# A change to a kernel

A Trainium2 kernel in raw Bass. Each change is traced through the code before it is run; then its result is given, and at the end why.

## The inputs

From the reference program:

~~~python
kernel_name = 'mk_conv_attn_hybrid_d2_conv_nchw128_r4_58730a'
~~~

The reference program's inputs, by name, type and shape:

~~~text
x: float32 [8, 32, 16, 16]
L0_conv_w_dw: float32 [16, 1, 5, 5]
L0_conv_ln_w: float32 [16]
L0_conv_w_off: float32 [3, 16]
L0_conv_wq: float32 [32, 32]
L0_conv_wk: float32 [32, 32]
L0_conv_wv: float32 [32, 32]
L0_conv_wo: float32 [32, 32]
L0_conv_rpe: float32 [4, 31, 31]
L1_ffn_gate_w: float32 [16, 32]
L1_ffn_gate_b: float32 [16]
L1_ffn_weight1: float32 [16, 33, 128]
L1_ffn_weight2: float32 [16, 129, 32]
~~~

## The kernel

This version passes the check below. Parts that the changes do not touch are left out, as marked.

~~~python
from contextlib import ExitStack
import numpy as np
import concourse.bass as bass
from concourse import mybir
F32 = mybir.dt.float32
BF16 = mybir.dt.bfloat16
U32 = mybir.dt.uint32
ALU = mybir.AluOpType
ACT = mybir.ActivationFunctionType
AX = mybir.AxisListType
P = 128
B, C = 8, 32
IMG = 16
M = IMG * IMG
NHALF = M // P
G = 2
GC = C // G
HG = 2
DH = C // (G * HG)
KS, STRIDE, PAD = 5, 4, 2
PADIMG = IMG + 2 * PAD
NK = IMG // STRIDE
N = NK * NK
RPE = 2 * IMG - 1
RPAD = RPE + 1
WIN = 24
NE, HID = 16, 128
E4 = P // C
EQ = NE // E4
TOPK = 8
NT = 2
B4 = B // NT
EPS = 1e-5
BUSY = [55, 0, 12, 24, 25, 20, 10, 10, 0, 30, 30, 10, 64, 20, 5, 5, 15, 10, 5]
QK_SCALE = float(DH) ** -0.5
OFFSET = 1.0 / NK * 0.5 * (IMG - 1)
SCORE_BOUND = float(C)
def columns(*widths):
    places, at = {}, 0
    for name, width in widths:
        places[name] = (at, at + width)
        at += width
    return places, at
CONST_COLS, NCONST = columns(
    ("same_b", B), ("eps", 1), ("one", 1), ("bound", 1), ("head", HG), ("ref_x", 1),
    ("ident", P), ("center", P), ("avg", P),
    ("same_b4", NT * B), ("frac_x", IMG), ("steps", 16), ("signs", 5 * 16), ("sample", 3 * N), ("rel_y", 4 * N))
CONST_CUTS = (0, CONST_COLS["ident"][0], CONST_COLS["same_b4"][0], NCONST)
WEIGHT_COLS, NWEIGHT = columns(
    ("wq", G * C), ("dw", KS * KS), ("ln_w", 1), ("w_off", 3), ("wkvo", 3 * G * C), ("rpe", G * HG * RPAD),
    ("gate_w", NE), ("gate_b", 1), ("bias1", NE), ("bias2", C))
WEIGHT_CUT = WEIGHT_COLS["wkvo"][0]
def shape_constants():
    c = np.zeros((P, NCONST), np.float32)
    def put(name, a):
        lo, hi = CONST_COLS[name]
        c[:, lo:hi] = np.broadcast_to(np.asarray(a, np.float64).reshape(len(a), -1), (P, hi - lo))
# ... lines 58 to 62 left out
    put("same_b", p[:, None] // GC == np.arange(B)[None, :])
    put("head", (p[:, None] % GC) // DH == np.arange(HG)[None, :])
    put("eps", np.full((P, 1), EPS))
    put("one", np.ones((P, 1)))
    put("bound", np.full((P, 1), -SCORE_BOUND))
    ref = (np.arange(NK) + 0.5) / NK * 2 - 1
    ref_y, ref_x = np.repeat(ref, NK), np.tile(ref, NK)
    half = 0.5 * (IMG - 1)
    query = (np.arange(IMG) + 0.5) / IMG * 2 - 1
# ... lines 72 to 75 left out
    signs = np.zeros((5, 16))
    for row, bit in enumerate((8, 4, 2, 1)):
        for j in range(bit, 16, bit):
            signs[row, j] = 1 if (j // bit) % 2 else -1
    signs[4, 1:] = 1
    put("signs", signs.reshape(1, -1) * np.ones((P, 1)))
    s = np.zeros((P, 3, N))
    for h in range(NHALF):
        s[:, h] = (p // IMG + h * (P // IMG))[:, None] - half * (ref_y + 1)[None, :]
    s[:, 2] = (p % IMG)[:, None] - half * (ref_x + 1)[None, :]
    put("sample", s)
    r = np.zeros((P, 4, N))
    for yq in range(4):
        y = 4 * yq + p // 32
        r[:, yq] = (half * query[y] + IMG - 1 - p % 32)[:, None] - half * ref_y[None, :]
    put("rel_y", r)
    put("same_b4", (p[:, None] // C + B4 * (np.arange(NT * B) // B)[None, :]) == (np.arange(NT * B) % B)[None, :])
    return c
def build(nc, x_in, consts_in, weights_in, w1_in, w2_in, out):
    with ExitStack() as ctx:
        def sb(name, shape, dt=F32):
            return ctx.enter_context(nc.sbuf_tensor(name, shape, dt))
        def bank(name, n=1):
            return ctx.enter_context(nc.psum_tensor(name, [P, n * 512], F32))
        def sem(name):
            return ctx.enter_context(nc.semaphore(name))
        ps = ctx.enter_context(nc.psum_tensor("ps", [P, 8 * 512], F32))
        def bank(n, cols=512):
            return ps[:, 512 * n:512 * n + cols]
# ... lines 105 to 109 left out
        def const(name):
            lo, hi = CONST_COLS[name]
            return cst[:, lo:hi]
        def weight(name):
            lo, hi = WEIGHT_COLS[name]
            return wts[:, lo:hi]
        ident, same_b = const("ident"), const("same_b")
# ... lines 117 to 126 left out
        wblk = sb("wblk", [P, 3, G, G, B, GC])
        woblk = sb("woblk", [P, G, B, C])
        gate_blk = sb("gate_blk", [P, NT, B, NE])
        rpe_blk = sb("rpe_blk", [P, G, 4, HG * RPAD])
# ... lines 131 to 142 left out
        zeros = sb("zeros", [P, P], BF16)
        th = sb("th", [P, 2, G * B * N])
        half_tanh = sb("half_tanh", [P, G * B * N])
        gate = sb("gate", [P, G * B * N])
        gate_m = sb("gate_m", [P, G, B, N])
        z_rel = sb("z_rel", [P, 4, G * B * N])
        a_rel = sb("a_rel", [P, 4, G * B * N])
        hat_rel = sb("hat_rel", [P, 4, G * B * N])
        z_smp = sb("z_smp", [P, 3, G * B * N])
        a_smp = sb("a_smp", [P, 3, G * B * N])
        hat_smp = sb("hat_smp", [P, 3, G * B * N])
        w_smp = sb("w_smp", [P, NHALF, G * B * N])
        xs = sb("xs", [P, G, B * N])
        kv = sb("kv", [P, HG, 2, G, B * N])
        vo = sb("vo", [P, G * HG, B * C])
        txh = sb("txh", [P, G])
        tx = sb("tx", [P, G])
        over = sb("over", [P, G, 16])
        signed = sb("signed", [P, G, 5, 16])
        bits = sb("bits", [P, G, 5])
        masks = sb("masks", [P, G, 5], U32)
        frac = sb("frac", [P, G])
        dist = sb("dist", [P, G, IMG])
        tap_next = sb("tap_next", [P, G, IMG])
        tap_prev = sb("tap_prev", [P, G, IMG])
        tap_nabs = sb("tap_nabs", [P, G, IMG])
        tap_here = sb("tap_here", [P, G, IMG])
        win = sb("win", [P, G, IMG * HG, WIN])
        prod = sb("prod", [P, G, 3, IMG * HG, IMG])
        bias = sb("bias", [P, G, HG, IMG, IMG])
        d_max = sb("d_max", [P, NHALF, 32])
        d_sub = sb("d_sub", [P, NHALF, 32, N])
        d_exp = sb("d_exp", [P, NHALF, 32, N])
# ... lines 176 to 224 left out
        t2t_ps = bank(2).rearrange("p (t m) -> p t m", t=NT)
        g_ps = bank(3, M)
        xs_ps = bank(4, G * P).rearrange("p (g n) -> p g n", g=G)
        kv_ps = bank(5).rearrange("p (w g n) -> p w g n", w=2, g=G)
        vo_ps = ps[:, 2048:3072].rearrange("p (k j) -> p k j", k=G * HG)
        masks_ps = bank(0, G * 5).bitcast(U32).rearrange("p (g k) -> p g k", g=G)
        o_ps = [bank(4 + h, B * C).rearrange("p (b c) -> p b c", b=B) for h in range(NHALF)]
# ... lines 232 to 237 left out
        lg_ps = ps[:, 3072:4096].rearrange("p (h k j) -> p h k j", h=NHALF, k=G * HG)
# ... lines 239 to 246 left out
        dve_step, pool_step, act_step = sem("dve_step"), sem("pool_step"), sem("act_step")
# ... lines 248 to 256 left out
        off_std_ready, off_n_ready, off_act_ready = sem("off_std_ready"), sem("off_n_ready"), sem("off_act_ready")
        off_blk_ready, off_done = sem("off_blk_ready"), sem("off_done")
        tanh_ready, txh_ready, half_tanh_ready = sem("tanh_ready"), sem("txh_ready"), sem("half_tanh_ready")
        z_smp_ready, hat_smp_ready = sem("z_smp_ready"), sem("hat_smp_ready")
        w_smp_ready, gate_m_ready = sem("w_smp_ready"), sem("gate_m_ready")
        z_rel_ready, hat_rel_ready = sem("z_rel_ready"), sem("hat_rel_ready")
        sampled, xs_ready, kv_done, kv_ready = sem("sampled"), sem("xs_ready"), sem("kv_done"), sem("kv_ready")
        vo_done, vo_copied = sem("vo_done"), sem("vo_copied")
        rows_done, win_copied, rows_used = sem("rows_done"), sem("win_copied"), sem("rows_used")
        shifts_done, right_ready, left_edge_zeroed = sem("shifts_done"), sem("right_ready"), sem("left_edge_zeroed")
        bias0_ready, bias1_ready = sem("bias0_ready"), sem("bias1_ready")
        logits_done, d_sub_ready = sem("logits_done"), sem("d_sub_ready")
        d_exp_ready, d_prob_ready = sem("d_exp_ready"), sem("d_prob_ready")
        prob_turned, prob_copied, att_done = sem("prob_turned"), sem("prob_copied"), sem("att_done")
# ... lines 271 to 284 left out
        def conv_view(g, i):
            rows = qpad[:, g, STRIDE * i:STRIDE * i + KS, :]
            return bass.AP(tensor=rows.tensor, offset=rows.offset,
                           ap=[list(rows.ap[0]), [STRIDE, NK], [PADIMG, KS], [1, KS]])
        block = ctx.enter_context(nc.Block())
        def tap_columns(w):
            return w.unsqueeze(1).to_broadcast([P, IMG * HG, w.shape[1]])
        @block.sync
        def _(sp):
            def load_const(n):
                cols = slice(CONST_CUTS[n], CONST_CUTS[n + 1])
                sp.dma_start(cst[:, cols], consts_in[:, cols]).then_inc(const_loaded[n], 16)
            sp.dma_start(x_sb[:, 0, :], x_in[0]).then_inc(x_loaded[0], 16)
            load_const(0)
            load_const(1)
            sp.dma_start(wts[:, WEIGHT_CUT:], weights_in[:, WEIGHT_CUT:]).then_inc(weights_loaded[1], 16)
            load_const(2)
            sp.dma_start(w1_sb[:, :, :], w1_in).then_inc(w1_loaded, 16)
            sp.wait_ge(y_ready, 1)
            sp.dma_start(out[0], y_sb[:, 0, :]).then_inc(stored, 16)
            sp.wait_ge(stored, 32)
        @block.gpsimd
        def _(pool):
            steps = [0]
            def link(ins):
                steps[0] += 1
                ins.then_inc(pool_step, 1)
                pool.wait_ge(pool_step, steps[0])
            nc.gpsimd.memset(qpad[:, :, :, :], 0.0).then_inc(qpad_zeroed, 1)
            nc.gpsimd.memset(prod[:, :, 1, :, 0:1], 0.0).then_inc(left_edge_zeroed, 1)
            nc.gpsimd.memset(pooled[:, :, :, :], 0.0).then_inc(pooled_zeroed, 1)
            def pool_mult(dst, a, b):
                return nc.gpsimd.tensor_tensor(dst, a, b, ALU.mult)
            def blocks(dst, src, n_groups, width):
                return nc.gpsimd.tensor_tensor(
                    dst, src.unsqueeze(2).to_broadcast([P, n_groups, B, width]),
                    same_b.unsqueeze(1).unsqueeze(3).to_broadcast([P, n_groups, B, width]), ALU.mult)
            pool.wait_ge(weights_loaded[0], 16)
            pool.wait_ge(const_loaded[0], 16)
            blocks(wblk[:, 0, 1], wq[:, 1].rearrange("p (g o) -> p g o", g=G), G, GC).then_inc(wq_ready, 1)
            pool.wait_ge(weights_loaded[1], 16)
            pool.wait_ge(const_loaded[2], 16)
            same_b4 = const("same_b4").rearrange("p (t b) -> p t b", t=NT)
            rpe = weight("rpe").rearrange("p (g k) -> p g k", g=G)
            nc.gpsimd.tensor_tensor(
                rpe_blk[:, :, :, :], rpe.unsqueeze(2).to_broadcast([P, G, 4, HG * RPAD]),
                same_b4[:, 0, 0:4].unsqueeze(1).unsqueeze(3).to_broadcast([P, G, 4, HG * RPAD]),
                ALU.mult).then_inc(rpe_blk_ready, 1)
            link(nc.gpsimd.tensor_scalar(wk_s[:, :, :], wkvo[:, 0], QK_SCALE, None, ALU.mult))
            for g in range(G):
                blocks(wblk[:, 1, g], wk_s[:, g].rearrange("p (g o) -> p g o", g=G), G, GC).then_inc(wkvo_ready, 1)
                blocks(wblk[:, 2, g], wkvo[:, 1, g].rearrange("p (g o) -> p g o", g=G), G, GC).then_inc(wkvo_ready, 1)
            pool.wait_ge(half_tanh_ready, 1)
            link(nc.gpsimd.tensor_scalar(gate[:, :], half_tanh[:, :], 0.5, 0.5, ALU.mult, ALU.add))
            for g in range(G):
                nc.gpsimd.tensor_tensor(
                    gate_m[:, g], gate[:, :].rearrange("p (g b n) -> p g b n", g=G, b=B)[:, g],
                    same_b.unsqueeze(2).to_broadcast([P, B, N]), ALU.mult).then_inc(gate_m_ready, 1)
            pool.wait_ge(hat_smp_ready, 1)
            for h in range(NHALF):
                nc.gpsimd.tensor_tensor(w_smp[:, h], hat_smp[:, h], hat_smp[:, 2], ALU.mult).then_inc(w_smp_ready, 1)
            for g in range(G):
                blocks(woblk[:, g].unsqueeze(1), wkvo[:, 2, g].unsqueeze(1), 1, C).then_inc(wkvo_ready, 1)
            pool.wait_ge(shifts_done, 1)
            here, left, right = (prod[:, 0, n] for n in range(3))
            pool_mult(here, win[:, 0, :, 0:IMG], tap_columns(tap_here[:, 0]))
            link(pool_mult(left[:, :, 1:IMG], win[:, 0, :, 0:IMG - 1], tap_columns(tap_prev[:, 0, 1:IMG])))
            pool.wait_ge(right_ready, 1)
            link(nc.gpsimd.tensor_tensor(here, here, right, ALU.add))
            out_0 = bias[:, 0].rearrange("p h y x -> p y h x")
            rows = "p (y h) x -> p y h x"
            nc.gpsimd.tensor_tensor(out_0, here.rearrange(rows, h=HG), left.rearrange(rows, h=HG),
                                    ALU.add).then_inc(bias0_ready, 1)
            nc.gpsimd.memset(t1_blk[:, :, :, :], 0.0).then_inc(t1_blk_zeroed, 1)
            nc.gpsimd.tensor_tensor(
                gate_blk[:, :, :, :], weight("gate_w").unsqueeze(1).unsqueeze(1).to_broadcast([P, NT, B, NE]),
                same_b4.unsqueeze(3).to_broadcast([P, NT, B, NE]), ALU.mult).then_inc(gate_blk_ready, 1)
        @block.scalar
        def _(act):
# ... lines 364 to 366 left out
            def load_table(func):
                n = warmed[0]
                warmed[0] += 1
                nc.scalar.activation(warm[:, n:n + 1], zeros[:, 0:1], func)
# ... lines 371 to 396 left out
            for j in range(2):
                act.wait_ge(off_done, j + 1)
                nc.scalar.activation(th[:, j], off_ps[j], ACT.Tanh).then_inc(tanh_ready, 1)
            act.wait_ge(off_done, 3)
            nc.scalar.activation(txh[:, :], tx_ps, ACT.Tanh).then_inc(txh_ready, 1)
            for k in range(2):
                act.wait_ge(z_rel_ready, 2 * k + 2)
                nc.scalar.activation(a_rel[:, 2 * k:2 * k + 2], z_rel[:, 2 * k:2 * k + 2], ACT.Abs).then_inc(act_step, 1)
            for k in range(2):
                act.wait_ge(act_step, k + 1)
                nc.scalar.activation(hat_rel[:, 2 * k:2 * k + 2], a_rel[:, 2 * k:2 * k + 2], ACT.Relu,
                                     bias=const("one"), scale=-1.0).then_inc(hat_rel_ready, 1)
            act.wait_ge(off_done, 4)
            nc.scalar.activation(half_tanh[:, :], off_ps[2], ACT.Tanh, scale=0.5).then_inc(half_tanh_ready, 1)
            act.wait_ge(z_smp_ready, 3)
            nc.scalar.activation(a_smp[:, :, :], z_smp[:, :, :], ACT.Abs).then_inc(act_step, 1)
            act.wait_ge(act_step, 3)
            nc.scalar.activation(hat_smp[:, :, :], a_smp[:, :, :], ACT.Relu, bias=const("one"),
                                 scale=-1.0).then_inc(hat_smp_ready, 1)
            for g in range(G):
                act.wait_ge(rows_done, g + 1)
                nc.scalar.activation(win[:, g], row_ps[g][:, :, 0:WIN], ACT.Copy).then_inc(win_copied, 1)
            load_table(ACT.Exp)
            act.wait_ge(kv_done, 1)
            for hh in range(HG):
                nc.scalar.activation(kv[:, hh].rearrange("p w g n -> p (w g n)"), bank(5), ACT.Copy,
                                     scale=const("head")[:, hh:hh + 1]).then_inc(kv_ready, 1)
            act.wait_ge(vo_done, 1)
            nc.scalar.activation(vo[:, :, :], vo_ps, ACT.Copy).then_inc(vo_copied, 1)
            for h in range(NHALF):
                act.wait_ge(d_sub_ready, h + 1)
                nc.scalar.activation(d_exp[:, h], d_sub[:, h], ACT.Exp).then_inc(d_exp_ready, 1)
            load_table(ACT.Sqrt)
            for h in range(NHALF):
                act.wait_ge(prob_turned, h + 1)
                nc.scalar.activation(prob_t[:, h], pt_ps[:, h], ACT.Copy).then_inc(prob_copied, 1)
            def layernorm(k):
                for h in range(NHALF):
                    act.wait_ge(ln_c_ready, NHALF * k + h + 1)
                    nc.scalar.activation(ln_sq[:, k, h], ln_c[:, k, h], ACT.Square).then_inc(ln_sq_ready, 1)
                for h in range(NHALF):
                    act.wait_ge(ln_ss_ready, NHALF * k + h + 1)
                    nc.scalar.activation(ln_std[:, k, h], ln_ss[:, k, h], ACT.Sqrt, bias=const("eps"),
                                         scale=1.0 / C).then_inc(ln_std_ready, 1)
# ... lines 441 to 470 left out
            nc.scalar.activation(hidden[:, :, :], hidden_in[:, :, :], ACT.Gelu).then_inc(hidden_ready, 1)
            act.wait_ge(y_done, 2)
            nc.scalar.activation(y_sb[:, 1, :], y_ps[1], ACT.Copy).then_inc(act_step, 1)
            act.wait_ge(act_step, 4)
            act.dma_start(out[1], y_sb[:, 1, :]).then_inc(stored, 16)
        @block.tensor
        def _(pe):
            mm = nc.tensor.matmul
            def keep_busy(n, n_bank):
                for _ in range(n):
                    mm(bank(n_bank, P), zeros[:, :], zeros[:, :], start=True, stop=True)
# ... lines 482 to 510 left out
            def offset(j):
                return mm(off_ps[j], weight("w_off")[:, j:j + 1].to_broadcast([P, P]), cols, start=True, stop=True)
# ... lines 513 to 521 left out
            pe.wait_ge(q_copied, G)
            for g in range(G):
                for yq in range(4):
                    pe.wait_ge(hat_rel_ready, yq // 2 + 1)
                    last = mm(row_ps[g][:, 8 * yq:8 * yq + 8].rearrange("p r c -> p (r c)"),
                              hat_rel[:, yq, g * P:(g + 1) * P], rpe_blk[:, g].rearrange("p k c -> p (k c)"),
                              start=True, stop=True)
                last.then_inc(rows_done, 1)
            keep_busy(BUSY[5], 5)
            pe.wait_ge(half_tanh_ready, 1)
            pe.wait_ge(w_smp_ready, 2)
            for g in range(G):
                for h in range(NHALF):
                    last = mm(xs_ps[:, g], xn_tok[:, h, g], w_smp[:, h, g * P:(g + 1) * P],
                              start=(h == 0), stop=(h == NHALF - 1))
            last.then_inc(sampled, 1)
            keep_busy(BUSY[6], 6)
            pe.wait_ge(xs_ready, 1)
            pe.wait_ge(wkvo_ready, 4)
            for w in range(2):
                for g in range(G):
                    for gi in range(G):
                        last = mm(kv_ps[:, w, g], wblk[:, 1 + w, gi, g].rearrange("p b o -> p (b o)"), xs[:, gi],
                                  start=(gi == 0), stop=(gi == G - 1))
            last.then_inc(kv_done, 1)
            keep_busy(BUSY[7], 6)
            pe.wait_ge(kv_ready, HG)
            pe.wait_ge(txh_ready, 1)
            for h in range(NHALF):
                for g in range(G):
                    for hh in range(HG):
                        mm(lg_ps[:, h, g * HG + hh], q_sb[:, g, h * P:(h + 1) * P], kv[:, hh, 0, g],
                           start=(g + hh == 0), stop=False, skip_group_check=True)
            pe.wait_ge(wkvo_ready, 6)
            for g in range(G):
                for hh in range(HG):
                    last = mm(vo_ps[:, g * HG + hh], kv[:, hh, 1, g], woblk[:, g].rearrange("p b o -> p (b o)"),
                              start=True, stop=True)
            last.then_inc(vo_done, 1)
            pe.wait_ge(rows_used, 1)
            keep_busy(BUSY[8], 1)
            for g in range(G):
                pe.wait_ge((bias0_ready, bias1_ready)[g], 1)
                for h in range(NHALF):
                    for hh in range(HG):
                        last = mm(lg_ps[:, h, g * HG + hh],
                                  bias[:, g, hh, 8 * h:8 * h + 8].rearrange("p y x -> p (y x)"), ident,
                                  start=False, stop=True, skip_group_check=True)
                    if g == G - 1:
                        last.then_inc(logits_done, 1)
            pe.wait_ge(rows_used, G)
            keep_busy(BUSY[9], 2)
            for h in range(NHALF):
# ... lines 575 to 592 left out
            def scores(n):
                t, pair = n // 2, n % 2
                pe.wait_ge(t1_copied[t], 3 + 2 * pair)
                for h in range(NHALF):
                    last = mm(s_ps[n][:, 512 * h:512 * h + 512], t1_t[:, t, h * P:(h + 1) * P],
                              t1_blk[:, t, 2 * pair:2 * pair + 2].rearrange("p b q -> p (b q)"), start=True, stop=True)
                last.then_inc(scores_done, 1)
            def attend(n):
                pe.wait_ge(exp_ready, n + 1 if n < B // 2 - 1 else n + 2)
                for b in (2 * n, 2 * n + 1):
                    for h in range(NHALF):
                        rows = slice(C * (b % B4), C * (b % B4) + C)
                        last = mm(ot_ps[b // B4][rows], t1[:, h, b], e_tok[:, n, h, b % 2],
                                  start=(h == 0), stop=(h == NHALF - 1))
                if n % 2 == 1:
                    last.then_inc(ot_done, 1)
            def turn_back(t):
                pe.wait_ge(ot_copied, t + 1)
                for h in range(NHALF):
                    last = nc.tensor.transpose(bank(4 + h)[:, t * P:(t + 1) * P], ot[:, t, h * P:(h + 1) * P], ident)
                last.then_inc(o_turned, 1)
# ... lines 614 to 678 left out
        def _(dve):
            steps = [0]
            def link(ins):
                steps[0] += 1
                ins.then_inc(dve_step, 1)
                dve.wait_ge(dve_step, steps[0])
# ... lines 685 to 715 left out
            link(nc.vector.reciprocal(off_rstd[:, :], off_std[:, :]))
            tt(off_n[:, :], off_w[:, :], off_rstd[:, :], ALU.mult).then_inc(off_n_ready, 1)
            dve.wait_ge(off_act_ready, 1)
            tt(off_blk[:, :, :, :],
               off_act[:, :].rearrange("p (g n) -> p g n", g=G).unsqueeze(2).to_broadcast([P, G, B, N]),
               same_b.unsqueeze(1).unsqueeze(3).to_broadcast([P, G, B, N]), ALU.mult).then_inc(off_blk_ready, 1)
            def distance(z, j, coordinates):
                return stt(out=z.rearrange("p (q n) -> p q n", n=N), in0=th[:, j].rearrange("p (q n) -> p q n", n=N),
                           scalar=-OFFSET, in1=coordinates.unsqueeze(1).to_broadcast([P, G * B, N]),
                           op0=ALU.mult, op1=ALU.add)
            dve.wait_ge(const_loaded[2], 16)
            dve.wait_ge(tanh_ready, 1)
            rel = const("rel_y").rearrange("p (k n) -> p k n", k=4)
            for k in range(4):
                distance(z_rel[:, k], 0, rel[:, k]).then_inc(z_rel_ready, 1)
            dve.wait_ge(tanh_ready, 2)
            smp = const("sample").rearrange("p (k n) -> p k n", k=3)
            for k in range(3):
                distance(z_smp[:, k], 0 if k < NHALF else 1, smp[:, k]).then_inc(z_smp_ready, 1)
            dve.wait_ge(txh_ready, 1)
            link(ts(tx[:, :], txh[:, :], -OFFSET, const("ref_x"), ALU.mult, ALU.add))
            link(tt(over[:, :, :], tx[:, :].unsqueeze(2).to_broadcast([P, G, 16]),
                    const("steps").unsqueeze(1).to_broadcast([P, G, 16]), ALU.is_ge))
            link(tt(signed[:, :, :, :], over[:, :, :].unsqueeze(2).to_broadcast([P, G, 5, 16]),
                    const("signs").rearrange("p (k j) -> p k j", k=5).unsqueeze(1).to_broadcast([P, G, 5, 16]),
                    ALU.mult))
            link(reduce(bits[:, :, :], signed[:, :, :, :], AX.X, ALU.add))
            nc.vector.tensor_copy(masks[:, :, :], bits[:, :, :])
            link(tt(frac[:, :], tx[:, :], bits[:, :, 4], ALU.subtract))
            link(tt(dist[:, :, :], frac[:, :].unsqueeze(2).to_broadcast([P, G, IMG]),
                    const("frac_x").unsqueeze(1).to_broadcast([P, G, IMG]), ALU.subtract))
            ts(tap_next[:, :, :], dist[:, :, :], 0.0, None, ALU.max)
            ts(tap_prev[:, :, :], dist[:, :, :], -1.0, 0.0, ALU.mult, ALU.max)
            link(stt(out=tap_nabs[:, :, :], in0=dist[:, :, :], scalar=-1.0, in1=dist[:, :, :], op0=ALU.mult,
                     op1=ALU.min))
            link(ts(tap_here[:, :, :], tap_nabs[:, :, :], 1.0, None, ALU.add))
            def shifts(g):
                dve.wait_ge(win_copied, g + 1)
                def shifted(width, bit, source, mask):
                    return nc.vector.copy_predicated(
                        win[:, g, :, 0:width], mask[:, g, bit:bit + 1].unsqueeze(2).to_broadcast(
                            [P, IMG * HG, width]), source)
                shifted(24, 0, row_ps[g][:, :, 8:32], masks).then_inc(rows_used, 1)
                dve.wait_ge(rows_used, g + 1)
                if g == 0:
                    link(nc.vector.tensor_copy(masks_ps, masks[:, :, :]))
                link(shifted(20, 1, win[:, g, :, 4:24], masks_ps))
                link(shifted(18, 2, win[:, g, :, 2:20], masks_ps))
                shifted(17, 3, win[:, g, :, 1:18], masks_ps).then_inc(shifts_done, 1)
                dve.wait_ge(shifts_done, g + 1)
            def right(g):
                return tt(prod[:, g, 2], win[:, g, :, 1:IMG + 1], tap_columns(tap_next[:, g]), ALU.mult)
            shifts(0)
            right(0).then_inc(right_ready, 1)
            dve.wait_ge(sampled, 1)
            dve.wait_ge(gate_m_ready, G)
            tt(xs[:, :, :], xs_ps, gate_m[:, :, :, :].rearrange("p g b n -> p g (b n)"), ALU.mult).then_inc(xs_ready, 1)
            shifts(1)
            here_1, left_1, right_1 = (prod[:, 1, n] for n in range(3))
            right(1)
            link(tt(here_1, win[:, 1, :, 0:IMG], tap_columns(tap_here[:, 1]), ALU.mult))
            dve.wait_ge(left_edge_zeroed, 1)
            tt(left_1[:, :, 1:IMG], win[:, 1, :, 0:IMG - 1], tap_columns(tap_prev[:, 1, 1:IMG]), ALU.mult)
            link(tt(here_1, here_1, right_1, ALU.add))
            rows = "p (y h) x -> p y h x"
            tt(bias[:, 1].rearrange("p h y x -> p y h x"), here_1.rearrange(rows, h=HG), left_1.rearrange(rows, h=HG),
               ALU.add).then_inc(bias1_ready, 1)
            lg_rows = [lg_ps[:, h].rearrange("p k (b n) -> p (k b) n", n=N) for h in range(NHALF)]
            for h in range(NHALF):
                dve.wait_ge(logits_done, h + 1)
                link(reduce(d_max[:, h], lg_rows[h], AX.X, ALU.max))
                tt(d_sub[:, h], lg_rows[h], d_max[:, h].unsqueeze(2).to_broadcast([P, 32, N]),
                   ALU.subtract).then_inc(d_sub_ready, 1)
            for h in range(NHALF):
                dve.wait_ge(d_exp_ready, h + 1)
# ... lines 791 to 794 left out
            def by_token(a):
                return a.unsqueeze(2).to_broadcast([P, B, C])
            def center(k, h, src):
                link(reduce(ln_sum[:, k, h], src[:, h], AX.X, ALU.add))
                stt(out=ln_c[:, k, h], in0=by_token(ln_sum[:, k, h]), scalar=-1.0 / C, in1=src[:, h], op0=ALU.mult,
                    op1=ALU.add).then_inc(ln_c_ready, 1)
            def normalize(k, dst, ready):
                for h in range(NHALF):
                    dve.wait_ge(ln_sq_ready, NHALF * k + h + 1)
                    reduce(ln_ss[:, k, h], ln_sq[:, k, h], AX.X, ALU.add).then_inc(ln_ss_ready, 1)
                for h in range(NHALF):
                    dve.wait_ge(ln_std_ready, NHALF * k + h + 1)
                    dve.wait_ge(ln_c_ready, NHALF * k + h + 1)
                    link(nc.vector.reciprocal(ln_rstd[:, k, h], ln_std[:, k, h]))
                    tt(dst[:, h], ln_c[:, k, h], by_token(ln_rstd[:, k, h]), ALU.mult).then_inc(ready, 1)
# ... lines 810 to 869 left out
def kernel(x, L0_conv_w_dw, L0_conv_ln_w, L0_conv_w_off, L0_conv_wq, L0_conv_wk, L0_conv_wv, L0_conv_wo, L0_conv_rpe,
# ... lines 871 to 875 left out
    def put(name, a):
        lo, hi = WEIGHT_COLS[name]
        a = np.asarray(a).reshape(len(a), -1)
        w[:, lo:hi] = np.tile(a, (P // len(a), 1))
# ... lines 880 to 901 left out
    args = [nc.dram_tensor(name, a.shape, mybir.dt.from_np(a.dtype), kind="ExternalInput").ap()
            for name, a in arrays.items()]
    y = nc.dram_tensor("y", (NT, P, M), F32, kind="ExternalOutput").ap()
# ... lines 905 to 908 left out
~~~

## The check

Each version is built for the chip and then run in the instruction-level simulator with its race detector on. The run must end, and the outputs must be finite and agree with the reference within bounds. A version can fail by a data race, a semaphore race, a deadlock, NaN or inf, wrong values, a read of memory that it has not written, or a refusal by the build. The simulator fills memory that was never written with NaN and refuses most reads of bytes that still belong to an earlier tile.

## Change 1, to the kernel above

~~~diff
--- before.py
+++ after.py
@@ -42,9 +42,10 @@
         at += width
     return places, at
 CONST_COLS, NCONST = columns(
-    ("same_b", B), ("eps", 1), ("one", 1), ("bound", 1), ("head", HG), ("ref_x", 1),
+    ("same_b", B), ("eps", 1), ("bound", 1), ("head", HG), ("ref_x", 1), ("at_row", 4), ("at_pixel", 3),
+    ("points", 2 * N),
     ("ident", P), ("center", P), ("avg", P),
-    ("same_b4", NT * B), ("frac_x", IMG), ("steps", 16), ("signs", 5 * 16), ("sample", 3 * N), ("rel_y", 4 * N))
+    ("same_b4", NT * B), ("minus_b4", B4), ("frac_x", IMG), ("steps", 16), ("signs", 5 * 16))
 CONST_CUTS = (0, CONST_COLS["ident"][0], CONST_COLS["same_b4"][0], NCONST)
 WEIGHT_COLS, NWEIGHT = columns(
     ("wq", G * C), ("dw", KS * KS), ("ln_w", 1), ("w_off", 3), ("wkvo", 3 * G * C), ("rpe", G * HG * RPAD),
@@ -63,7 +64,6 @@
     put("same_b", p[:, None] // GC == np.arange(B)[None, :])
     put("head", (p[:, None] % GC) // DH == np.arange(HG)[None, :])
     put("eps", np.full((P, 1), EPS))
-    put("one", np.ones((P, 1)))
     put("bound", np.full((P, 1), -SCORE_BOUND))
     ref = (np.arange(NK) + 0.5) / NK * 2 - 1
     ref_y, ref_x = np.repeat(ref, NK), np.tile(ref, NK)
@@ -79,17 +79,11 @@
             signs[row, j] = 1 if (j // bit) % 2 else -1
     signs[4, 1:] = 1
     put("signs", signs.reshape(1, -1) * np.ones((P, 1)))
-    s = np.zeros((P, 3, N))
-    for h in range(NHALF):
-        s[:, h] = (p // IMG + h * (P // IMG))[:, None] - half * (ref_y + 1)[None, :]
-    s[:, 2] = (p % IMG)[:, None] - half * (ref_x + 1)[None, :]
-    put("sample", s)
-    r = np.zeros((P, 4, N))
-    for yq in range(4):
-        y = 4 * yq + p // 32
-        r[:, yq] = (half * query[y] + IMG - 1 - p % 32)[:, None] - half * ref_y[None, :]
-    put("rel_y", r)
+    put("points", half * np.stack([ref_y, ref_x])[None] * np.ones((P, 1, 1)))
+    put("at_row", np.stack([half * query[4 * k + p // 32] + IMG - 1 - p % 32 for k in range(4)], 1))
+    put("at_pixel", np.stack([p // IMG - half, p // IMG + P // IMG - half, p % IMG - half], 1))
     put("same_b4", (p[:, None] // C + B4 * (np.arange(NT * B) // B)[None, :]) == (np.arange(NT * B) % B)[None, :])
+    put("minus_b4", -1.0 * (p[:, None] // C == np.arange(B4)[None, :]))
     return c
 def build(nc, x_in, consts_in, weights_in, w1_in, w2_in, out):
     with ExitStack() as ctx:
@@ -145,12 +139,11 @@
         half_tanh = sb("half_tanh", [P, G * B * N])
         gate = sb("gate", [P, G * B * N])
         gate_m = sb("gate_m", [P, G, B, N])
-        z_rel = sb("z_rel", [P, 4, G * B * N])
+        points = sb("points", [P, 2, G * B * N])
         a_rel = sb("a_rel", [P, 4, G * B * N])
-        hat_rel = sb("hat_rel", [P, 4, G * B * N])
-        z_smp = sb("z_smp", [P, 3, G * B * N])
+        minus_hat_rel = sb("minus_hat_rel", [P, 4, G * B * N])
         a_smp = sb("a_smp", [P, 3, G * B * N])
-        hat_smp = sb("hat_smp", [P, 3, G * B * N])
+        minus_hat_smp = sb("minus_hat_smp", [P, 3, G * B * N])
         w_smp = sb("w_smp", [P, NHALF, G * B * N])
         xs = sb("xs", [P, G, B * N])
         kv = sb("kv", [P, HG, 2, G, B * N])
@@ -165,11 +158,12 @@
         dist = sb("dist", [P, G, IMG])
         tap_next = sb("tap_next", [P, G, IMG])
         tap_prev = sb("tap_prev", [P, G, IMG])
-        tap_nabs = sb("tap_nabs", [P, G, IMG])
+        tap_both = sb("tap_both", [P, G, IMG])
         tap_here = sb("tap_here", [P, G, IMG])
         win = sb("win", [P, G, IMG * HG, WIN])
-        prod = sb("prod", [P, G, 3, IMG * HG, IMG])
-        bias = sb("bias", [P, G, HG, IMG, IMG])
+        here = sb("here", [P, G, HG, IMG, IMG])
+        left = sb("left", [P, G, HG, IMG, IMG])
+        right = sb("right", [P, G, HG, IMG, IMG])
         d_max = sb("d_max", [P, NHALF, 32])
         d_sub = sb("d_sub", [P, NHALF, 32, N])
         d_exp = sb("d_exp", [P, NHALF, 32, N])
@@ -257,14 +251,17 @@
         off_std_ready, off_n_ready, off_act_ready = sem("off_std_ready"), sem("off_n_ready"), sem("off_act_ready")
         off_blk_ready, off_done = sem("off_blk_ready"), sem("off_done")
         tanh_ready, txh_ready, half_tanh_ready = sem("tanh_ready"), sem("txh_ready"), sem("half_tanh_ready")
-        z_smp_ready, hat_smp_ready = sem("z_smp_ready"), sem("hat_smp_ready")
+        points_ready, a_rel_ready = sem("points_ready"), sem("a_rel_ready")
+        a_smp_ready, hat_smp_ready = sem("a_smp_ready"), sem("hat_smp_ready")
         w_smp_ready, gate_m_ready = sem("w_smp_ready"), sem("gate_m_ready")
-        z_rel_ready, hat_rel_ready = sem("z_rel_ready"), sem("hat_rel_ready")
-        sampled, xs_ready, kv_done, kv_ready = sem("sampled"), sem("xs_ready"), sem("kv_done"), sem("kv_ready")
+        hat_rel_ready, masks_ready, taps_ready = sem("hat_rel_ready"), sem("masks_ready"), sem("taps_ready")
+        sampled, xs_ready = sem("sampled"), sem("xs_ready")
+        k_done, v_done, k_ready, v_ready = sem("k_done"), sem("v_done"), sem("k_ready"), sem("v_ready")
         vo_done, vo_copied = sem("vo_done"), sem("vo_copied")
         rows_done, win_copied, rows_used = sem("rows_done"), sem("win_copied"), sem("rows_used")
-        shifts_done, right_ready, left_edge_zeroed = sem("shifts_done"), sem("right_ready"), sem("left_edge_zeroed")
-        bias0_ready, bias1_ready = sem("bias0_ready"), sem("bias1_ready")
+        shifts_done, left_edge_zeroed = sem("shifts_done"), sem("left_edge_zeroed")
+        sides_ready = [sem(f"sides_ready{g}") for g in range(G)]
+        here_ready = [sem(f"here_ready{g}") for g in range(G)]
         logits_done, d_sub_ready = sem("logits_done"), sem("d_sub_ready")
         d_exp_ready, d_prob_ready = sem("d_exp_ready"), sem("d_prob_ready")
         prob_turned, prob_copied, att_done = sem("prob_turned"), sem("prob_copied"), sem("att_done")
@@ -287,8 +284,10 @@
             return bass.AP(tensor=rows.tensor, offset=rows.offset,
                            ap=[list(rows.ap[0]), [STRIDE, NK], [PADIMG, KS], [1, KS]])
         block = ctx.enter_context(nc.Block())
-        def tap_columns(w):
-            return w.unsqueeze(1).to_broadcast([P, IMG * HG, w.shape[1]])
+        def tap(engine, product, g, shift, weights, x0=0):
+            return engine.tensor_tensor(
+                product[:, g, :, :, x0:], win[:, g, :, x0 + shift:IMG + shift].rearrange("p (y h) x -> p h y x", h=HG),
+                weights[:, g, x0:].unsqueeze(1).unsqueeze(1).to_broadcast([P, HG, IMG, IMG - x0]), ALU.mult)
         @block.sync
         def _(sp):
             def load_const(n):
@@ -311,10 +310,8 @@
                 ins.then_inc(pool_step, 1)
                 pool.wait_ge(pool_step, steps[0])
             nc.gpsimd.memset(qpad[:, :, :, :], 0.0).then_inc(qpad_zeroed, 1)
-            nc.gpsimd.memset(prod[:, :, 1, :, 0:1], 0.0).then_inc(left_edge_zeroed, 1)
+            nc.gpsimd.memset(left[:, :, :, :, 0:1], 0.0).then_inc(left_edge_zeroed, 1)
             nc.gpsimd.memset(pooled[:, :, :, :], 0.0).then_inc(pooled_zeroed, 1)
-            def pool_mult(dst, a, b):
-                return nc.gpsimd.tensor_tensor(dst, a, b, ALU.mult)
             def blocks(dst, src, n_groups, width):
                 return nc.gpsimd.tensor_tensor(
                     dst, src.unsqueeze(2).to_broadcast([P, n_groups, B, width]),
@@ -328,12 +325,21 @@
             rpe = weight("rpe").rearrange("p (g k) -> p g k", g=G)
             nc.gpsimd.tensor_tensor(
                 rpe_blk[:, :, :, :], rpe.unsqueeze(2).to_broadcast([P, G, 4, HG * RPAD]),
-                same_b4[:, 0, 0:4].unsqueeze(1).unsqueeze(3).to_broadcast([P, G, 4, HG * RPAD]),
+                const("minus_b4").unsqueeze(1).unsqueeze(3).to_broadcast([P, G, 4, HG * RPAD]),
                 ALU.mult).then_inc(rpe_blk_ready, 1)
             link(nc.gpsimd.tensor_scalar(wk_s[:, :, :], wkvo[:, 0], QK_SCALE, None, ALU.mult))
             for g in range(G):
                 blocks(wblk[:, 1, g], wk_s[:, g].rearrange("p (g o) -> p g o", g=G), G, GC).then_inc(wkvo_ready, 1)
                 blocks(wblk[:, 2, g], wkvo[:, 1, g].rearrange("p (g o) -> p g o", g=G), G, GC).then_inc(wkvo_ready, 1)
+            pool.wait_ge(masks_ready, 1)
+            link(nc.gpsimd.tensor_tensor(frac[:, :], tx[:, :], bits[:, :, 4], ALU.subtract))
+            link(nc.gpsimd.tensor_tensor(dist[:, :, :], frac[:, :].unsqueeze(2).to_broadcast([P, G, IMG]),
+                                         const("frac_x").unsqueeze(1).to_broadcast([P, G, IMG]), ALU.subtract))
+            nc.gpsimd.tensor_scalar(tap_next[:, :, :], dist[:, :, :], 0.0, None, ALU.max)
+            link(nc.gpsimd.tensor_scalar(tap_prev[:, :, :], dist[:, :, :], -1.0, 0.0, ALU.mult, ALU.max))
+            link(nc.gpsimd.tensor_tensor(tap_both[:, :, :], tap_next[:, :, :], tap_prev[:, :, :], ALU.add))
+            nc.gpsimd.tensor_scalar(tap_here[:, :, :], tap_both[:, :, :], -1.0, 1.0, ALU.mult,
+                                    ALU.add).then_inc(taps_ready, 1)
             pool.wait_ge(half_tanh_ready, 1)
             link(nc.gpsimd.tensor_scalar(gate[:, :], half_tanh[:, :], 0.5, 0.5, ALU.mult, ALU.add))
             for g in range(G):
@@ -342,19 +348,16 @@
                     same_b.unsqueeze(2).to_broadcast([P, B, N]), ALU.mult).then_inc(gate_m_ready, 1)
             pool.wait_ge(hat_smp_ready, 1)
             for h in range(NHALF):
-                nc.gpsimd.tensor_tensor(w_smp[:, h], hat_smp[:, h], hat_smp[:, 2], ALU.mult).then_inc(w_smp_ready, 1)
+                nc.gpsimd.tensor_tensor(w_smp[:, h], minus_hat_smp[:, h], minus_hat_smp[:, 2],
+                                        ALU.mult).then_inc(w_smp_ready, 1)
             for g in range(G):
                 blocks(woblk[:, g].unsqueeze(1), wkvo[:, 2, g].unsqueeze(1), 1, C).then_inc(wkvo_ready, 1)
             pool.wait_ge(shifts_done, 1)
-            here, left, right = (prod[:, 0, n] for n in range(3))
-            pool_mult(here, win[:, 0, :, 0:IMG], tap_columns(tap_here[:, 0]))
-            link(pool_mult(left[:, :, 1:IMG], win[:, 0, :, 0:IMG - 1], tap_columns(tap_prev[:, 0, 1:IMG])))
-            pool.wait_ge(right_ready, 1)
-            link(nc.gpsimd.tensor_tensor(here, here, right, ALU.add))
-            out_0 = bias[:, 0].rearrange("p h y x -> p y h x")
-            rows = "p (y h) x -> p y h x"
-            nc.gpsimd.tensor_tensor(out_0, here.rearrange(rows, h=HG), left.rearrange(rows, h=HG),
-                                    ALU.add).then_inc(bias0_ready, 1)
+            pool.wait_ge(taps_ready, 1)
+            tap(nc.gpsimd, left, 0, -1, tap_prev, 1)
+            link(tap(nc.gpsimd, right, 0, 1, tap_next))
+            nc.gpsimd.tensor_tensor(left[:, 0], left[:, 0], right[:, 0], ALU.add).then_inc(sides_ready[0], 1)
+            tap(nc.gpsimd, here, 0, 0, tap_here).then_inc(here_ready[0], 1)
             nc.gpsimd.memset(t1_blk[:, :, :, :], 0.0).then_inc(t1_blk_zeroed, 1)
             nc.gpsimd.tensor_tensor(
                 gate_blk[:, :, :, :], weight("gate_w").unsqueeze(1).unsqueeze(1).to_broadcast([P, NT, B, NE]),
@@ -399,33 +402,31 @@
                 nc.scalar.activation(th[:, j], off_ps[j], ACT.Tanh).then_inc(tanh_ready, 1)
             act.wait_ge(off_done, 3)
             nc.scalar.activation(txh[:, :], tx_ps, ACT.Tanh).then_inc(txh_ready, 1)
-            for k in range(2):
-                act.wait_ge(z_rel_ready, 2 * k + 2)
-                nc.scalar.activation(a_rel[:, 2 * k:2 * k + 2], z_rel[:, 2 * k:2 * k + 2], ACT.Abs).then_inc(act_step, 1)
-            for k in range(2):
-                act.wait_ge(act_step, k + 1)
-                nc.scalar.activation(hat_rel[:, 2 * k:2 * k + 2], a_rel[:, 2 * k:2 * k + 2], ACT.Relu,
-                                     bias=const("one"), scale=-1.0).then_inc(hat_rel_ready, 1)
+            def distance(a, k, axis, place):
+                act.wait_ge(points_ready, axis + 1)
+                return nc.scalar.activation(a[:, k], points[:, axis], ACT.Abs, bias=const(place)[:, k:k + 1],
+                                            scale=-1.0)
+            for k in range(4):
+                distance(a_rel, k, 0, "at_row").then_inc(a_rel_ready, 1)
+            for k in range(3):
+                distance(a_smp, k, 0 if k < NHALF else 1, "at_pixel").then_inc(a_smp_ready, 1)
             act.wait_ge(off_done, 4)
             nc.scalar.activation(half_tanh[:, :], off_ps[2], ACT.Tanh, scale=0.5).then_inc(half_tanh_ready, 1)
-            act.wait_ge(z_smp_ready, 3)
-            nc.scalar.activation(a_smp[:, :, :], z_smp[:, :, :], ACT.Abs).then_inc(act_step, 1)
-            act.wait_ge(act_step, 3)
-            nc.scalar.activation(hat_smp[:, :, :], a_smp[:, :, :], ACT.Relu, bias=const("one"),
-                                 scale=-1.0).then_inc(hat_smp_ready, 1)
             for g in range(G):
                 act.wait_ge(rows_done, g + 1)
                 nc.scalar.activation(win[:, g], row_ps[g][:, :, 0:WIN], ACT.Copy).then_inc(win_copied, 1)
             load_table(ACT.Exp)
-            act.wait_ge(kv_done, 1)
-            for hh in range(HG):
-                nc.scalar.activation(kv[:, hh].rearrange("p w g n -> p (w g n)"), bank(5), ACT.Copy,
-                                     scale=const("head")[:, hh:hh + 1]).then_inc(kv_ready, 1)
+            for w, done, ready in ((0, k_done, k_ready), (1, v_done, v_ready)):
+                act.wait_ge(done, 1)
+                for hh in range(HG):
+                    nc.scalar.activation(kv[:, hh, w], kv_ps[:, w], ACT.Copy,
+                                         scale=const("head")[:, hh:hh + 1]).then_inc(ready, 1)
+            act.wait_ge(d_sub_ready, 1)
+            nc.scalar.activation(d_exp[:, 0], d_sub[:, 0], ACT.Exp).then_inc(d_exp_ready, 1)
+            act.wait_ge(d_sub_ready, 2)
+            nc.scalar.activation(d_exp[:, 1], d_sub[:, 1], ACT.Exp).then_inc(d_exp_ready, 1)
             act.wait_ge(vo_done, 1)
             nc.scalar.activation(vo[:, :, :], vo_ps, ACT.Copy).then_inc(vo_copied, 1)
-            for h in range(NHALF):
-                act.wait_ge(d_sub_ready, h + 1)
-                nc.scalar.activation(d_exp[:, h], d_sub[:, h], ACT.Exp).then_inc(d_exp_ready, 1)
             load_table(ACT.Sqrt)
             for h in range(NHALF):
                 act.wait_ge(prob_turned, h + 1)
@@ -471,7 +472,7 @@
             nc.scalar.activation(hidden[:, :, :], hidden_in[:, :, :], ACT.Gelu).then_inc(hidden_ready, 1)
             act.wait_ge(y_done, 2)
             nc.scalar.activation(y_sb[:, 1, :], y_ps[1], ACT.Copy).then_inc(act_step, 1)
-            act.wait_ge(act_step, 4)
+            act.wait_ge(act_step, 1)
             act.dma_start(out[1], y_sb[:, 1, :]).then_inc(stored, 16)
         @block.tensor
         def _(pe):
@@ -522,9 +523,9 @@
             pe.wait_ge(q_copied, G)
             for g in range(G):
                 for yq in range(4):
-                    pe.wait_ge(hat_rel_ready, yq // 2 + 1)
+                    pe.wait_ge(hat_rel_ready, yq + 1)
                     last = mm(row_ps[g][:, 8 * yq:8 * yq + 8].rearrange("p r c -> p (r c)"),
-                              hat_rel[:, yq, g * P:(g + 1) * P], rpe_blk[:, g].rearrange("p k c -> p (k c)"),
+                              minus_hat_rel[:, yq, g * P:(g + 1) * P], rpe_blk[:, g].rearrange("p k c -> p (k c)"),
                               start=True, stop=True)
                 last.then_inc(rows_done, 1)
             keep_busy(BUSY[5], 5)
@@ -538,37 +539,42 @@
             keep_busy(BUSY[6], 6)
             pe.wait_ge(xs_ready, 1)
             pe.wait_ge(wkvo_ready, 4)
-            for w in range(2):
+            for w, done in ((0, k_done), (1, v_done)):
                 for g in range(G):
                     for gi in range(G):
                         last = mm(kv_ps[:, w, g], wblk[:, 1 + w, gi, g].rearrange("p b o -> p (b o)"), xs[:, gi],
                                   start=(gi == 0), stop=(gi == G - 1))
-            last.then_inc(kv_done, 1)
+                last.then_inc(done, 1)
             keep_busy(BUSY[7], 6)
-            pe.wait_ge(kv_ready, HG)
+            def turn_on(part, g, done=None):
+                for h in range(NHALF):
+                    for hh in range(HG):
+                        last = mm(lg_ps[:, h, g * HG + hh],
+                                  part[:, g, hh, 8 * h:8 * h + 8].rearrange("p y x -> p (y x)"), ident,
+                                  start=False, stop=True, skip_group_check=True)
+                    if done is not None:
+                        last.then_inc(done, 1)
+            pe.wait_ge(k_ready, HG)
             pe.wait_ge(txh_ready, 1)
             for h in range(NHALF):
                 for g in range(G):
                     for hh in range(HG):
                         mm(lg_ps[:, h, g * HG + hh], q_sb[:, g, h * P:(h + 1) * P], kv[:, hh, 0, g],
                            start=(g + hh == 0), stop=False, skip_group_check=True)
+            pe.wait_ge(rows_used, 1)
+            keep_busy(BUSY[8], 1)
+            for g in range(G):
+                pe.wait_ge(sides_ready[g], 1)
+                turn_on(left, g)
+                pe.wait_ge(here_ready[g], 1)
+                turn_on(here, g, logits_done if g == G - 1 else None)
+            pe.wait_ge(v_ready, HG)
             pe.wait_ge(wkvo_ready, 6)
             for g in range(G):
                 for hh in range(HG):
                     last = mm(vo_ps[:, g * HG + hh], kv[:, hh, 1, g], woblk[:, g].rearrange("p b o -> p (b o)"),
                               start=True, stop=True)
             last.then_inc(vo_done, 1)
-            pe.wait_ge(rows_used, 1)
-            keep_busy(BUSY[8], 1)
-            for g in range(G):
-                pe.wait_ge((bias0_ready, bias1_ready)[g], 1)
-                for h in range(NHALF):
-                    for hh in range(HG):
-                        last = mm(lg_ps[:, h, g * HG + hh],
-                                  bias[:, g, hh, 8 * h:8 * h + 8].rearrange("p y x -> p (y x)"), ident,
-                                  start=False, stop=True, skip_group_check=True)
-                    if g == G - 1:
-                        last.then_inc(logits_done, 1)
             pe.wait_ge(rows_used, G)
             keep_busy(BUSY[9], 2)
             for h in range(NHALF):
@@ -719,19 +725,16 @@
             tt(off_blk[:, :, :, :],
                off_act[:, :].rearrange("p (g n) -> p g n", g=G).unsqueeze(2).to_broadcast([P, G, B, N]),
                same_b.unsqueeze(1).unsqueeze(3).to_broadcast([P, G, B, N]), ALU.mult).then_inc(off_blk_ready, 1)
-            def distance(z, j, coordinates):
-                return stt(out=z.rearrange("p (q n) -> p q n", n=N), in0=th[:, j].rearrange("p (q n) -> p q n", n=N),
-                           scalar=-OFFSET, in1=coordinates.unsqueeze(1).to_broadcast([P, G * B, N]),
-                           op0=ALU.mult, op1=ALU.add)
+            for axis in range(2):
+                dve.wait_ge(tanh_ready, axis + 1)
+                stt(out=points[:, axis].rearrange("p (q n) -> p q n", n=N),
+                    in0=th[:, axis].rearrange("p (q n) -> p q n", n=N), scalar=OFFSET,
+                    in1=const("points")[:, axis * N:(axis + 1) * N].unsqueeze(1).to_broadcast([P, G * B, N]),
+                    op0=ALU.mult, op1=ALU.add).then_inc(points_ready, 1)
+            for k in range(4):
+                dve.wait_ge(a_rel_ready, k + 1)
+                ts(minus_hat_rel[:, k], a_rel[:, k], -1.0, 0.0, ALU.add, ALU.min).then_inc(hat_rel_ready, 1)
             dve.wait_ge(const_loaded[2], 16)
-            dve.wait_ge(tanh_ready, 1)
-            rel = const("rel_y").rearrange("p (k n) -> p k n", k=4)
-            for k in range(4):
-                distance(z_rel[:, k], 0, rel[:, k]).then_inc(z_rel_ready, 1)
-            dve.wait_ge(tanh_ready, 2)
-            smp = const("sample").rearrange("p (k n) -> p k n", k=3)
-            for k in range(3):
-                distance(z_smp[:, k], 0 if k < NHALF else 1, smp[:, k]).then_inc(z_smp_ready, 1)
             dve.wait_ge(txh_ready, 1)
             link(ts(tx[:, :], txh[:, :], -OFFSET, const("ref_x"), ALU.mult, ALU.add))
             link(tt(over[:, :, :], tx[:, :].unsqueeze(2).to_broadcast([P, G, 16]),
@@ -740,15 +743,10 @@
                     const("signs").rearrange("p (k j) -> p k j", k=5).unsqueeze(1).to_broadcast([P, G, 5, 16]),
                     ALU.mult))
             link(reduce(bits[:, :, :], signed[:, :, :, :], AX.X, ALU.add))
-            nc.vector.tensor_copy(masks[:, :, :], bits[:, :, :])
-            link(tt(frac[:, :], tx[:, :], bits[:, :, 4], ALU.subtract))
-            link(tt(dist[:, :, :], frac[:, :].unsqueeze(2).to_broadcast([P, G, IMG]),
-                    const("frac_x").unsqueeze(1).to_broadcast([P, G, IMG]), ALU.subtract))
-            ts(tap_next[:, :, :], dist[:, :, :], 0.0, None, ALU.max)
-            ts(tap_prev[:, :, :], dist[:, :, :], -1.0, 0.0, ALU.mult, ALU.max)
-            link(stt(out=tap_nabs[:, :, :], in0=dist[:, :, :], scalar=-1.0, in1=dist[:, :, :], op0=ALU.mult,
-                     op1=ALU.min))
-            link(ts(tap_here[:, :, :], tap_nabs[:, :, :], 1.0, None, ALU.add))
+            nc.vector.tensor_copy(masks[:, :, :], bits[:, :, :]).then_inc(masks_ready, 1)
+            dve.wait_ge(masks_ready, 1)
+            dve.wait_ge(a_smp_ready, 3)
+            ts(minus_hat_smp[:, :, :], a_smp[:, :, :], -1.0, 0.0, ALU.add, ALU.min).then_inc(hat_smp_ready, 1)
             def shifts(g):
                 dve.wait_ge(win_copied, g + 1)
                 def shifted(width, bit, source, mask):
@@ -763,23 +761,17 @@
                 link(shifted(18, 2, win[:, g, :, 2:20], masks_ps))
                 shifted(17, 3, win[:, g, :, 1:18], masks_ps).then_inc(shifts_done, 1)
                 dve.wait_ge(shifts_done, g + 1)
-            def right(g):
-                return tt(prod[:, g, 2], win[:, g, :, 1:IMG + 1], tap_columns(tap_next[:, g]), ALU.mult)
             shifts(0)
-            right(0).then_inc(right_ready, 1)
             dve.wait_ge(sampled, 1)
             dve.wait_ge(gate_m_ready, G)
             tt(xs[:, :, :], xs_ps, gate_m[:, :, :, :].rearrange("p g b n -> p g (b n)"), ALU.mult).then_inc(xs_ready, 1)
             shifts(1)
-            here_1, left_1, right_1 = (prod[:, 1, n] for n in range(3))
-            right(1)
-            link(tt(here_1, win[:, 1, :, 0:IMG], tap_columns(tap_here[:, 1]), ALU.mult))
+            dve.wait_ge(taps_ready, 1)
             dve.wait_ge(left_edge_zeroed, 1)
-            tt(left_1[:, :, 1:IMG], win[:, 1, :, 0:IMG - 1], tap_columns(tap_prev[:, 1, 1:IMG]), ALU.mult)
-            link(tt(here_1, here_1, right_1, ALU.add))
-            rows = "p (y h) x -> p y h x"
-            tt(bias[:, 1].rearrange("p h y x -> p y h x"), here_1.rearrange(rows, h=HG), left_1.rearrange(rows, h=HG),
-               ALU.add).then_inc(bias1_ready, 1)
+            tap(nc.vector, left, 1, -1, tap_prev, 1)
+            link(tap(nc.vector, right, 1, 1, tap_next))
+            tt(left[:, 1], left[:, 1], right[:, 1], ALU.add).then_inc(sides_ready[1], 1)
+            tap(nc.vector, here, 1, 0, tap_here).then_inc(here_ready[1], 1)
             lg_rows = [lg_ps[:, h].rearrange("p k (b n) -> p (k b) n", n=N) for h in range(NHALF)]
             for h in range(NHALF):
                 dve.wait_ge(logits_done, h + 1)
~~~

### Trace

1. The hunks, in order.
 - `CONST_COLS`: drops `one`, `sample`, `rel_y`. Adds `at_row` (4), `at_pixel` (3) and `points` (32) before `ident`, and `minus_b4` (4) in the last cut.
 - `shape_constants`: matching `put` calls.
 - SBUF: `z_rel`, `z_smp`, `prod`, `bias` go. `points`, `here`, `left`, `right` come, and the hats become negated.
 - Semaphores: the `z_*`, `kv_*`, `right_ready` and `bias*` ones are replaced by `points_ready`, `a_rel_ready`, `a_smp_ready`, `masks_ready`, `taps_ready`, `k_done`/`v_done`, `k_ready`/`v_ready`, `sides_ready[g]` and `here_ready[g]`.
 - `tap` replaces `tap_columns`.
 - Pool: computes the taps, negates `rpe_blk`, and does group 0's `left`/`right`/`here`.
 - ACT: distances by `Abs` with a bias, split kv copies, exps moved before the `vo` copy, final `act_step` 1.
 - PE: k and v signalled apart, `turn_on`, `vo` matmuls moved after the logits.
 - DVE: `points`, the two minus-hats, group 1 taps.

2. Are the constants the same numbers? Old: z = at - 1.875*th - half*ref. New: `points` = 1.875*th + half*ref, and ACT computes |-points + at|. For pixels, old `p // IMG + 8h - half*(ref+1)` equals `at_pixel` minus half*ref. `ref` repeats `NK` values, giving N = 16 columns per axis, and the slice `axis * N:(axis + 1) * N` selects y then x. Agrees.

3. Does the sign survive? `ts(..., -1.0, 0.0, ALU.add, ALU.min)` gives min(a-1, 0) = -relu(1-a). The row product uses `minus_b4`, whose mask `p // C == 0..3` equals old `same_b4[:, 0, 0:4]`, so the two minus signs cancel. `w_smp` multiplies two minus-hats. Both signs cancel.

4. Who loads the new constants? `minus_b4` and `frac_x` are in the last cut, and Pool waits `const_loaded[2]` at 16 before using them. `at_row`, `at_pixel` and `points` are in cut 0, along with `same_b`, `eps` and `head`. The first DVE and ACT waits on that cut are in lines left out. DVE already reads `same_b` from cut 0 in `off_blk` ahead of `points`, and ACT's distances follow `points_ready`, so they inherit that order.

5. Distance chain by hand. DVE writes `points[:, 0]` after `tanh_ready` 1 and `points[:, 1]` after 2. ACT issues both tanhs and `txh`, then a_rel k=0..3 waiting `points_ready` 1, then a_smp k=0,1 waiting 1 and k=2 waiting 2. DVE k=0 waits `a_rel_ready` 1, k=3 waits 4, then `a_smp_ready` 3. PE yq=0 waits `hat_rel_ready` 1 and yq=3 waits 4. Each count has one incrementing engine, and no cycle forms.

6. Taps. Pool waits `masks_ready` 1, incremented by the DVE copy that follows linked `tx` and `bits`. `frac` and `dist` are linked, and `tap_both` follows the link on `tap_prev`. The result 1-(next+prev) is 1-|dist|, the old `tap_nabs` + 1. DVE waits `taps_ready` 1 before its taps. Closed.

7. Tap views. For shift -1, x0=1, the source is `win[..., 0:15]` and the destination `left[..., 1:]`, 15 columns each. For shift 1 the source is `1:17`, within `WIN` = 24. Rearranging `(y h) x` to `h y x` matches [HG, IMG, width]. Column 0 of `left` is zeroed by Pool; DVE waits `left_edge_zeroed`, and Pool's own in-place add comes much later in its queue, after linked steps. All operands are SBUF, as GpSimd requires. In-place `left + right` follows the link.

8. Logits. The first k matmul per h has start=True in bank 6+h, and the rest accumulate in disjoint columns, which the Trainium skill's PSUM page allows within a bank. `left` then `here` add up to the former bias. At g=1, `logits_done` fires after h=0 on bank 6 while PE goes on to bank 7, so the DVE read of bank 6 is apart from PE.

9. kv production. `kv_ps = bank(5).rearrange("p (w g n) -> ...", w=2, g=G)`: 512 fp32 columns is one 2 KiB bank, with k in columns 0..255 and v in 256..511. Formerly one `kv_done` followed all eight matmuls. Now `for w, done in ((0, k_done), (1, v_done))`:
 - w=0: four matmuls into columns 0..255, the last increments `k_done`.
 - w=1: four matmuls into columns 256..511 of the same bank, issued with no wait between.
 ACT runs `act.wait_ge(done, 1)` with `k_done`, then `nc.scalar.activation(kv[:, hh, w], kv_ps[:, w], ACT.Copy, ...)` for hh=0 and 1.

10. Does anything hold w=1 until ACT has finished reading columns 0..255? PE's next wait is `pe.wait_ge(k_ready, HG)`, placed after all w=1 matmuls and after `keep_busy(BUSY[7], 6)`. ACT's wait for `v_done` comes after both k copies. Thus the k reads by ACT and the v writes by PE in bank 5, all four quadrants, have no ordering.

11. Do disjoint columns excuse it? The Trainium skill's PSUM page says a TensorE write and a ScalarE read on one bank and quadrant collide even at disjoint columns, and sets the guard by bank and quadrant, not by address. Four matmuls of 128 columns are issued right behind the one that releases ACT, so the overlap is the normal schedule if ACT is waiting. ACT's prior work is `win` copies and a table load, far from holding it until v is complete by any semaphore.

12. Remaining places. `vo_ps` covers banks 4 and 5; PE waits `v_ready` 2 before writing, and ACT's in-order k copies precede, so that reuse is ordered. Bank 4's `xs_ps` was read before `xs_ready`. ACT waits `d_sub_ready` 1 and 2 before `vo_done`; PE reaches the logits without waiting on either exp or `vo`, so there is no deadlock. `act_step` loses three increments (two rel, one sample), so 4 becomes 1. SBUF use shrinks.

13. Weighing. Arithmetic, counts and initialisation come out right. The one fault is bank 5: PE's v matmuls against ACT's k copies, a PSUM bank conflict that no semaphore orders. It would be reported as a race. The doubt is only whether the detector judges by bank or by bytes, since the bytes are disjoint.

Verdict before the run: it fails with a data race (chance of passing: 21 in 100).

### Result

The version failed with a data race.

~~~text
PsumBankConflict: PSUM bank conflict (core 0): Activation READ(ps) and the earlier PE WRITE(ps) both use PSUM bank 5, partitions 0-31, and nothing orders them: the earlier instruction is PE instruction #185 and engine Activation is only synchronized with PE instructions through #181.
Prior Instruction I-440 :  PE Matmult out=[dt.float32@ps_set+2944:[[4096, 128], [1, 128]]] in=[dt.float32@xs_set+128:[[256, 128], [1, 128]], dt.float32@wblk_set+1408:[[1536, 128], [1, 128]]] start_tensor_calc=False stop_tensor_calc=True tile_size=(128, 128) tile_position=(0, 0)  update:S[v_done]++1
Current Instruction I-165 : ACT Activation wait:S[k_done]>=1 out=[dt.float32@kv_set:[[1024, 128], [1, 256]]] in=[dt.float32@ps_set+2560:[[4096, 128], [1, 256]], 0, dt.float32@cst_set+10:[[568, 128], [1, 1]], 0] func=ActivationFunctionType.Copy  update:S[k_ready]++1
~~~

## Trying a fix

Step 10 found it: I-440, the last v matmul, writes `ps` column 2944 with `v_done`; I-165, released by `k_done`, reads from 2560. Both lie in bank 5. A repair must give k and v separate banks; waiting on `k_ready` before v would forfeit the split.

~~~diff
--- before.py
+++ after.py
@@ -220,5 +220,5 @@
         g_ps = bank(3, M)
         xs_ps = bank(4, G * P).rearrange("p (g n) -> p g n", g=G)
-        kv_ps = bank(5).rearrange("p (w g n) -> p w g n", w=2, g=G)
+        kv_ps = ps[:, 2048:3072].rearrange("p (w g n) -> p w g n", w=2, g=2 * G)[:, :, 0:G]
         vo_ps = ps[:, 2048:3072].rearrange("p (k j) -> p k j", k=G * HG)
         masks_ps = bank(0, G * 5).bitcast(U32).rearrange("p (g k) -> p g k", g=G)
~~~

k now takes columns 2048..2303 of bank 4 and v 2560..2815 of bank 5, so ACT's k copies meet no PE write there. Bank 4 held `xs_ps`, whose DVE read ends before `xs_ready`, on which PE waits. The `vo` matmuls follow `v_ready` 2, after both pairs of copies. No count changes. The remaining risk is a second conflict hidden behind this one, likely in left-out lines; that seems modest. Chance of passing: 85 in 100.

The patched version passed the check.

The run confirms that nothing in the check objects to k in bank 4 and v in bank 5; the patched version was not run on a chip. The patch cures the fault and adds no wait, so ACT may still copy k while PE computes v. Separate banks were not the only repair: a wait for `k_ready` before the v matmuls would order the two accesses as well, but would end that overlap. The feared second conflict in left-out lines did not appear.

## Why change 1 failed

The rule that decides the case is on the PSUM page of the Trainium skill: a TensorE write and a ScalarE read of one bank and quadrant need an order between them, even at disjoint columns. Before change 1, the single `kv_done` on the last of all eight matmuls kept ACT out of the bank until PE had finished there.

The fault is real on a chip where the accesses overlap: the page reports `PSUM_COLLISION` and wrong data for colliding reads. Not run on a chip.

The trace in hindsight. The forecast was right, by the right cause; steps 9 to 11 decided it. The result settles the doubt of step 13: the detector judges by bank, since the bytes in the message are disjoint. Step 4 rested partly on left-out first waits for cut 0; the pass of the patched version, which leaves those lines alone, supports it in the simulator.

To carry over. When one completion semaphore over several matmul groups is split so that a reader can start early, check that the later groups write a different PSUM bank from the one being read, or other quadrants of it, or wait for the reader; separate columns of one bank are not enough.
